# A change to a kernel

A Trainium2 kernel in raw Bass. Each change is traced through the code before it is run; then its result is given, and at the end why.

## The inputs

The reference program's inputs, by name, type and shape:

~~~text
x: float32 [2, 128, 256]
ctx_2048: float32 [2, 2048, 256]
mask_BxS2_bk0: bool [2, 2048]
L0_attn_in_proj_w: float32 [256, 1024]
L0_attn_conv_w: float32 [512, 1, 4]
L0_attn_conv_b: float32 [512]
L0_attn_x_proj_w: float32 [512, 160]
L0_attn_dt_proj_w: float32 [128, 512]
L0_attn_dt_proj_b: float32 [512]
L0_attn_out_proj_w: float32 [512, 256]
L0_attn_A_log: float32 [512, 16]
L0_attn_D_param: float32 [512]
L0_ffn_gate_w: float32 [16, 256]
L0_ffn_w13: float32 [16, 352, 256]
L0_ffn_w2: float32 [16, 256, 176]
L0_ffn_sw13: float32 [704, 256]
L0_ffn_sw2: float32 [256, 352]
~~~

## The kernel

This version passes the check below. Parts that the changes do not touch are left out, as marked.

~~~python
from contextlib import ExitStack
import concourse.bass as bass
from concourse import mybir
F32 = mybir.dt.float32
F32R = mybir.dt.float32r
BF16 = mybir.dt.bfloat16
U8 = mybir.dt.uint8
ALU = mybir.AluOpType
ACT = mybir.ActivationFunctionType
AX = mybir.AxisListType
def build(nc, x, ctx_t, ctx_n, mask, in_w, chan, rows, x_w, dt_w, out_w, gate_w, w13, w2, bc_rows, out):
    P = 128
    B, T, D = x.shape
    KEYS = ctx_n.shape[1]
    KD = D // P
    KB = KEYS // 512
    C = out_w.shape[0]
    CT = C // P
    R = dt_w.shape[0]
    N = (x_w.shape[1] - R) // 2
    TAPS = 4
    E = gate_w.shape[1]
    PAIRS = w13.shape[0]
    I = w13.shape[3] // 2
    TOPK = 6
    HC = [(0, P), (P, P), (2 * P, 2 * I - 2 * P)]
    SCALE = float(D) ** -0.5
    LN_EPS, RMS_EPS = 1e-5, 1e-6
    MASKED = -1e30
    QUARTERS = 4
    with ExitStack() as ctx:
        def sb(name, shape, dt=F32):
            return ctx.enter_context(nc.sbuf_tensor(name, shape, dt))
        def psum(name, shape, dt=F32):
            return ctx.enter_context(nc.psum_tensor(name, shape, dt))
        def sem(name):
            return ctx.enter_context(nc.semaphore(name))
# ... lines 38 to 41 left out
        in_ps = work[:, 0:2].rearrange("p a k -> p (a k)")
        def y_ps(b, lo, hi):
            if lo == CT - 1:
                return work[:, 0, lo * P:hi * P] if b else xt_ps[:, 0:P]
            return (work[:, 2] if b else tok_ps)[:, lo * P:hi * P]
        def sc_ps(b, j):
            return acc_ps[:, :] if b and j == KB - 1 else work[:, (3, 2, 4)[j] if b else j, :]
        def ro_ps(b):
            return work[:, 3, 0:D] if b else tok_ps[:, 0:D]
        conv_ps = xt_ps
        def z_ps(b):
            return work[:, 2] if b else tok_ps
        def z_tiles(b):
            return z_ps(b).rearrange("p (c t) -> p c t", c=CT)
        def yT_ps(b, lo, hi):
            if not b and lo:
                return xt_ps[:, P:2 * P]
            return work[:, 1 if b else 3, lo * P:hi * P]
        def op_ps(b):
            return work[:, 2, 0:D] if b else tok_ps[:, D:2 * D]
        def xT_ps(l, b):
            return work[:, 1, 0:D] if l == 2 and b else xt_ps[:, 0:D]
        def lg_ps(b):
            return work[:, 2, D:D + E] if b else xt_ps[:, D:D + E]
        def gu_ps(k):
            return work[:, (3, 5, 4)[k % 3]]
        xp_ps = xt_ps[:, D:D + R + 2 * N]
        h_ps = acc_ps
        gate_ps = tr_ps
        dtT_ps = tr_ps[:, 0:T]
        bcT_ps = acc_ps[0:2 * N, 0:T]
        w13_len = PAIRS * KD * 4 * I
        w2_len = PAIRS * 3 * D
        big = sb("big", [P, w13_len + w2_len])
        ctx_len = KD * KEYS
        def ctxT_sb(b):
            return big[:, 2 * b * ctx_len:(2 * b + 1) * ctx_len].rearrange("p (c k) -> p c k", c=KD)
        def ctxN_sb(b):
            return big[:, (2 * b + 1) * ctx_len:(2 * b + 2) * ctx_len].rearrange("p (c d) -> p c d", d=D)
        def w13_sb(p):
            n = KD * 4 * I
            return big[:, p * n:(p + 1) * n].rearrange("p (c e i) -> p c e i", c=KD, e=2)
        def w2_off(p):
            return w13_len + (PAIRS - 1 - p) * 3 * D
        def w2_sb(p):
            return big[:, w2_off(p):w2_off(p) + 3 * D].rearrange("p (c d) -> p c d", c=3)
# ... lines 88 to 92 left out
        NCH = TAPS + 2 + N
        CONV_PE = (CT // 2, CT)
# ... lines 95 to 104 left out
        x_sb = sb("x_sb", [P, B, D])
# ... lines 106 to 109 left out
        mv = sb("mv", [P, B, 3, 2])
        ve = sb("ve", [P, B, 3])
        rstd = sb("rstd", [P, B, 3])
        xn_sb = sb("xn_sb", [P, B, D])
        xT_sb = sb("xT_sb", [P, B, KD, T])
        probs = sb("probs", [P, 2, KEYS])
        p_sb = probs[:, 0, :]
        pT_sb = probs[:, 1, :].rearrange("p (c t) -> p c t", t=T)
        bc0 = sb("bc0", [P, 2 * N * T])
        bc_sb = [bc0[:, :], probs[:, :, :].rearrange("p a k -> p (a k)")]
        mx4 = sb("mx4", [P, B, KB])
        mx = sb("mx", [P, B])
        mxa = sb("mxa", [P, 1])
        nma = sb("nma", [P, 1])
        fa = sb("fa", [P, 1])
        sab = sb("sab", [P, 2])
        rva = sb("rva", [P, 1])
        nm = sb("nm", [P, B])
        valid = sb("valid", [P, B])
        sum4 = sb("sum4", [P, B, KB])
        rsum = sb("rsum", [P, B])
        rinv = sb("rinv", [P, B])
        rvalid = sb("rvalid", [P, B])
# ... lines 133 to 148 left out
        NH = N // 2
        with ExitStack() as scan_room:
            dA = scan_room.enter_context(nc.sbuf_tensor("dA", [P, 4, NH, T], F32))
            st = scan_room.enter_context(nc.sbuf_tensor("st", [P, 4, NH, T], F32))
# ... lines 153 to 158 left out
        mask_u8 = st[0:1, 0:2].rearrange("p k n t -> p (k n t)")[:, 0:B * KEYS // 4].bitcast(U8)
# ... lines 160 to 165 left out
        mask_sb = st[0:1, 2:4].rearrange("p k n t -> p (k n t)").bitcast(BF16)
# ... lines 167 to 181 left out
        ld_mask, ld_inw, ld_chan, ld_rows = sem("ld_mask"), sem("ld_inw"), sem("ld_chan"), sem("ld_rows")
        ld_xw, ld_dtw, ld_outw, ld_gw = sem("ld_xw"), sem("ld_dtw"), sem("ld_outw"), sem("ld_gw")
        ld_ctxT = [[sem(f"ld_ctxT{b}{j}") for j in range(KB)] for b in range(B)]
        ld_ctxN = [[sem(f"ld_ctxN{b}{j}") for j in range(2)] for b in range(B)]
        ld_ffn = [sem(f"ld_ffn{p}") for p in range(PAIRS)]
        ld_x = [sem(f"ld_x{b}") for b in range(B)]
        ld_bc = [[sem(f"ld_bc{b}{q}") for q in range(QUARTERS)] for b in range(B)]
        bc_saved, stored = sem("bc_saved"), sem("stored")
        s = {}
        for name in """zeroed ident_ready mask_ready ones_ready consts_ready
                half_ready A_exp A_ready pads_ready dA0_ready
                diag_ready
                scores_ready max4_done max_done nm_ready valid_ready probs_ready pT_psum pT_act pT_dve
                readout_ready sum_done rinv_done rvalid_ready x1_ready
                h_ready gate_ready hpad_ready taps_ready half_ident_ready conv_ready tanh_h u_ready tanh_g sg_ready
                xp_ready ss_ready sse_ready rr_ready dtn_ready bcn_ready
                dtT_psum dtT_ready bcT_psum bcT_ready z_psum abs_ready e_ready w_ready nc_ready
                ln_ready q_ready dt_ready dtu_ready y_psum
                dA_ready dBu_ready scan_done mulC_done yg_ready yT_psum yT_ready
# ... lines 201 to 206 left out
        bn_done, var_ready, ve_ready = sem("bn_done"), sem("var_ready"), sem("ve_ready")
        rstd_ready, xn_ready, xT_psum, xT_ready = sem("rstd_ready"), sem("xn_ready"), sem("xT_psum"), sem("xT_ready")
        Y_PARTS = [(0, 0, CT - 1), (0, CT - 1, CT), (1, 0, CT - 1), (1, CT - 1, CT)]
        def pT_copied(eng, b, j):
            eng.wait_ge(s["pT_dve" if j < KB // 2 else "pT_act"], KB // 2 * b + j % (KB // 2) + 1)
        QUARTER = N // 2 * T
        DT_PARTS = (slice(0, 1), slice(1, CT))
        def w13_flat(p):
            return big[:, p * n13:(p + 1) * n13]
        def gate_up_used(eng, k):
            if k < 2 * PAIRS:
                eng.wait_ge(s["t1_ready"], k + 1)
                eng.wait_ge(s["up_ready"], k + 1)
            else:
                eng.wait_ge(s["hf_ready"], k - 2 * PAIRS + 1)
        def gate_used(eng, k):
            if k < 2 * PAIRS:
                eng.wait_ge(s["prod_ready"], k // 2 + 1)
            else:
                eng.wait_ge(s["hf_ready"], k - 2 * PAIRS + 1)
        block = ctx.enter_context(nc.Block())
        @block.sync
        def _(sp):
            def load_ctx(b):
                src = ctx_t[b].rearrange("(c p) k -> p c k", p=P)
                for j in range(KB):
                    sp.dma_start(ctxT_sb(b)[:, :, j * 512:(j + 1) * 512],
                                 src[:, :, j * 512:(j + 1) * 512]).then_inc(ld_ctxT[b][j], 16)
                nat = ctx_n[b].rearrange("(c p) d -> p c d", p=P)
                half = KEYS // P // 2
                for j in range(2):
                    sp.dma_start(ctxN_sb(b)[:, j * half:(j + 1) * half, :],
                                 nat[:, j * half:(j + 1) * half, :]).then_inc(ld_ctxN[b][j], 16)
            sp.dma_start(x_sb[:, 0, :], x[0]).then_inc(ld_x[0], 16)
            sp.dma_start(mask_u8[:, :], mask).then_inc(ld_mask, 16)
            load_ctx(0)
            sp.dma_start(x_sb[:, 1, :], x[1]).then_inc(ld_x[1], 16)
            sp.dma_start(inw_sb[:, :, :], in_w.rearrange("(c p) n -> p c n", p=P)).then_inc(ld_inw, 16)
            sp.dma_start(chan_sb[:, :, :], chan).then_inc(ld_chan, 16)
            sp.dma_start(rows_sb[:, :, :], rows.rearrange("a c p -> c a p")).then_inc(ld_rows, 16)
            sp.dma_start(xw_sb[:, :, :], x_w.rearrange("(c p) n -> p c n", p=P)).then_inc(ld_xw, 16)
            sp.dma_start(dtw_sb[:, :], dt_w).then_inc(ld_dtw, 16)
            load_ctx(1)
            sp.dma_start(outw_sb[:, :, :], out_w.rearrange("(c p) n -> p c n", p=P)).then_inc(ld_outw, 16)
            sp.dma_start(gw_sb[:, :, :], gate_w.rearrange("(c p) n -> p c n", p=P)).then_inc(ld_gw, 16)
            def load_w13(p):
                sp.dma_start(w13_sb(p), w13[p].rearrange("(c k) e i -> k c e i", k=P)).then_inc(ld_ffn[p], 16)
            def load_w2(p):
                rows = w2[p * 2 * I:(p + 1) * 2 * I, :]
                sp.dma_start(w2_sb(p)[:, 0:2, :],
                             rows[0:2 * P, :].rearrange("(c k) d -> k c d", k=P)).then_inc(ld_ffn[p], 16)
                sp.dma_start(w2_sb(p)[0:HC[2][1], 2, :], rows[2 * P:2 * I, :]).then_inc(ld_ffn[p], 16)
            def spread_bc(b):
                sp.wait_ge(s["bcT_ready"], b + 1)
                sp.dma_start(bc_rows[b].rearrange("a h (n t) -> (a h n) t", t=T), bcT[:, b, :]).then_inc(bc_saved, 16)
                sp.wait_ge(bc_saved, 16 * (b + 1))
                for q in range(QUARTERS):
                    sp.dma_start(bc_sb[b][:, q * QUARTER:(q + 1) * QUARTER],
                                 bc_rows[b, q // 2, q % 2:q % 2 + 1, :].to_broadcast([P, QUARTER])).then_inc(ld_bc[b][q], 16)
            spread_bc(0)
            sp.wait_ge(s["readout_ready"], 1)
            n13 = KD * 4 * I
            early = [p for p in range(PAIRS) if (p + 1) * n13 <= 2 * ctx_len]
            early2 = [p for p in range(PAIRS) if w2_off(p) >= 4 * ctx_len]
            for p in early:
                load_w13(p)
                if p in early2:
                    load_w2(p)
            sp.wait_ge(s["readout_ready"], 2)
            for p in range(PAIRS):
                if p not in early:
                    load_w13(p)
                if p not in early2 or p not in early:
                    load_w2(p)
            spread_bc(1)
            for b in range(B):
                sp.wait_ge(s["fin_ready"], b + 1)
                sp.dma_start(out[b], fin_sb[:, b, :]).then_inc(stored, 16)
            sp.wait_ge(stored, 16 * B)
        @block.gpsimd
        def _(pool):
            g = nc.gpsimd
            def identity():
                g.memset(ident[:, :], 0.0).then_inc(s["zeroed"], 1)
                pool.wait_ge(s["zeroed"], 1)
                g.affine_select(out=ident[:, :], in_=ident[:, :], compare_op=ALU.not_equal, fill=1.0, base=0,
                                pattern=[[-1, P]], channel_multiplier=1).then_inc(s["ident_ready"], 1)
                g.memset(neghalf[:, :], -0.5).then_inc(s["consts_ready"], 1)
                pool.wait_ge(s["consts_ready"], 1)
            def rsqrt_var(l, b):
                pool.wait_ge(var_ready, B * l + b + 1)
                g.tensor_scalar(ve[:, b, l:l + 1], mv[:, b, l, 1:2], LN_EPS, None, ALU.add).then_inc(ve_ready, 1)
                pool.wait_ge(ve_ready, B * l + b + 1)
                g.tensor_tensor(rstd[:, b, l:l + 1], ve[:, b, l:l + 1], neghalf[:, 0:1],
                                ALU.pow).then_inc(rstd_ready, 1)
            def rsqrt_rms(b):
                pool.wait_ge(s["ss_ready"], 3 * (b + 1))
                g.tensor_scalar(sse[:, b, :], ss[:, b, :], RMS_EPS, None, ALU.add).then_inc(s["sse_ready"], 1)
                pool.wait_ge(s["sse_ready"], b + 1)
                g.tensor_tensor(rr[:, b, :], sse[:, b, :], neghalf[:, :], ALU.pow).then_inc(s["rr_ready"], 1)
            def make_taps(k):
                pool.wait_ge(s["half_ready"], 1)
                lo, hi = CT // 2 * k, CT // 2 * (k + 1)
                n = TAPS * (hi - lo)
                g.tensor_tensor(taps[:, lo:hi].rearrange("p c k q -> p (c k) q"),
                                ident[:, :].unsqueeze(1).to_broadcast([P, n, P]),
                                half_sb[:, lo:hi, :].rearrange("p c k -> p (c k)").unsqueeze(2).to_broadcast([P, n, P]),
                                ALU.mult).then_inc(s["taps_ready"], 1)
# ... lines 315 to 323 left out
            def low(p):
                pool.wait_ge(s["hi_ready"], p + 1)
                if p == 0:
                    pool.wait_ge(s["y_psum"], 4 * CT)
                if p >= 2:
                    pool.wait_ge(s["gu_ready"], 2 * (PAIRS + p - 2) + 2)
                g.tensor_tensor(w13_lo[:, p % 2, n13 // 2:n13], w13_flat(p)[:, n13 // 2:n13], w13_hi[:, p % 3, n13 // 2:n13].bitcast(F32),
                                ALU.subtract).then_inc(s["lo_pool"], 1)
            def product(p):
                pool.wait_ge(s["t1_ready"], 2 * p + 2)
                pool.wait_ge(s["up_ready"], 2 * p + 2)
                if p >= 3:
                    pool.wait_ge(s["tr_ready"], p - 2)
                k = 2 * p % 4
                g.tensor_tensor(h0_sb[:, p % 3].rearrange("p (e i) -> p e i", e=2), tg[:, k:k + 2, :],
                                up_w[:, k:k + 2, :], ALU.mult).then_inc(s["prod_ready"], 1)
# ... lines 340 to 383 left out
        def _(act):
            a = nc.scalar
            def xT_copy(l, b):
                act.wait_ge(xT_psum, B * l + b + 1)
                a.copy(xT_sb[:, b].rearrange("p c t -> p (c t)"), xT_ps(l, b)).then_inc(xT_ready, 1)
            def softmax_exp(b, lo, hi):
                first = not b and lo < KB // 2
                if first:
                    act.wait_ge(s["nma_ready"], 1)
                else:
                    act.wait_ge(s["nm_ready"], b + 1)
                for j in range(lo, hi):
                    a.activation(p_sb[:, j * 512:(j + 1) * 512], sc_ps(b, j), ACT.Exp,
                                 bias=nma[:, :] if first else nm[:, b:b + 1], scale=SCALE, accum_out=sum4[:, b, j:j + 1]).then_inc(s["probs_ready"], 1)
            def rescale():
                act.wait_ge(s["nm_ready"], 1)
                act.wait_ge(s["maxa_done"], 1)
                a.activation(fa[:, :], mxa[:, :], ACT.Exp, bias=nm[:, 0:1], scale=SCALE).then_inc(s["fa_ready"], 1)
            def pT_copy(b, j):
                act.wait_ge(s["pT_psum"], KB * b + j + 1)
                a.copy(probs[:, 1, j * 512:(j + 1) * 512], sc_ps(b, j)).then_inc(s["pT_act"], 1)
            def gate_tanh(b):
                if b:
                    act.wait_ge(s["dt_ready"], 2 * b)
                act.wait_ge(s["gate_ready"], b + 1)
                a.activation(thg[:, :, :].rearrange("p c t -> p (c t)"), gate_ps[:, :], ACT.Tanh,
                             scale=0.5).then_inc(s["tanh_g"], 1)
            def hpad_copy(b):
                if b:
# ... lines 413 to 430 left out
            def squares(b):
                act.wait_ge(s["xp_ready"], b + 1)
                for k, (lo, n) in enumerate([(0, R), (R, N), (R + N, N)]):
                    a.activation(z_sb[:, k, 0:n], xp_ps[:, lo:lo + n], ACT.Square, scale=float(n) ** -0.5,
                                 accum_out=ss[:, b, k:k + 1]).then_inc(s["ss_ready"], 1)
            def softplus_exp(b):
                act.wait_ge(s["z_psum"], b + 1)
                a.activation(th[:, :, :], z_tiles(b), ACT.Abs).then_inc(s["abs_ready"], 1)
                act.wait_ge(s["abs_ready"], b + 1)
                a.activation(thg[:, :, :], th[:, :, :], ACT.Exp, scale=-1.0).then_inc(s["e_ready"], 1)
            def softplus_ln(b):
                act.wait_ge(s["w_ready"], b + 1)
                for part in DT_PARTS:
                    a.activation(th[:, part, :], cg[:, part, :], ACT.Ln).then_inc(s["ln_ready"], 1)
            def decay_rates():
                act.wait_ge(ld_chan, 16)
                a.activation(negA_sb[:, :, :], chan_sb[:, :, TAPS + 2:NCH], ACT.Exp).then_inc(s["A_exp"], 1)
            def load_exp():
                a.preload_act_table(ACT.Exp)
# ... lines 450 to 463 left out
            def gate_exp(b):
                act.wait_ge(s["nlg_ready"], b + 1)
                a.activation(ex[:, :], lg_ps(b), ACT.Exp, bias=nlg[:, b:b + 1],
                             accum_out=exs[:, :]).then_inc(s["ex_ready"], 1)
            def ffn_tanh(b, p, *es):
                for e in es or range(2):
# ... lines 470 to 489 left out
            def x_high():
                act.wait_ge(xT_ready, 2 * B + 2)
                a.copy(x_hi[:, :], xT_sb[:, 1].rearrange("p c t -> p (c t)")).then_inc(s["x_hi_ready"], 1)
            def yT_copy(q):
                b, lo, hi = Y_PARTS[q]
                act.wait_ge(s["yT_psum"], q + 1)
                a.copy(u_sb[:, b, lo:hi].rearrange("p c t -> p (c t)"), yT_ps(b, lo, hi)).then_inc(s["yT_ready"], 1)
            def hT_copy(b, p):
                k = PAIRS * b + p
                act.wait_ge(s["tr_ready"], k + 1)
                if k >= 2:
                    act.wait_ge(s["w2_done"], k - 1)
                a.copy(hT[:, k % 2, 0:2 * P], tr_ps[:, 0:2 * P]).then_inc(s["hT_ready"], 1)
                m = HC[2][1]
                a.copy(hT[0:m, k % 2, 2 * P:3 * P], tr_ps[0:m, 2 * P:3 * P]).then_inc(s["hT_ready"], 1)
# ... lines 505 to 621 left out
        def _(dve):
            v = nc.vector
            def ln_stats(l, b, src):
                if l == 0:
                    dve.wait_ge(ld_x[b], 16)
                v.bn_stats(stats[:, b, l, :], src).then_inc(bn_done, 1)
                dve.wait_ge(bn_done, B * l + b + 1)
                v.bn_aggr(mv[:, b, l, :], stats[:, b, l, :]).then_inc(var_ready, 1)
            def ln_apply(l, b, src):
                if l:
                    dve.wait_ge(xT_psum, B * (l - 1) + b + 1)
                dve.wait_ge(rstd_ready, B * l + b + 1)
                v.tensor_scalar(xn_sb[:, b, :], src, mv[:, b, l, 0:1], rstd[:, b, l:l + 1],
                                ALU.subtract, ALU.mult).then_inc(xn_ready, 1)
            def norm1(b):
                ln_apply(1, b, x1_sb[:, b, :])
            def norm2(b):
                ln_apply(2, b, x2_sb[:, b, :])
            def bank_max(b, j):
                dve.wait_ge(s["scores_ready"], KB * b + j + 1)
                v.reduce_max(mx4[:, b, j:j + 1], sc_ps(b, j), AX.X).then_inc(s["max4_done"], 1)
            def group_max():
                dve.wait_ge(s["max4_done"], KB // 2)
                v.reduce_max(mxa[:, :], mx4[:, 0, 0:KB // 2], AX.X).then_inc(s["maxa_done"], 1)
                dve.wait_ge(s["maxa_done"], 1)
                v.tensor_scalar(nma[:, :], mxa[:, :], -SCALE, None, ALU.mult).then_inc(s["nma_ready"], 1)
            def row_max(b):
                dve.wait_ge(s["max4_done"], KB * (b + 1))
                v.reduce_max(mx[:, b:b + 1], mx4[:, b, :], AX.X).then_inc(s["max_done"], 1)
                dve.wait_ge(s["max_done"], b + 1)
                v.tensor_scalar(nm[:, b:b + 1], mx[:, b:b + 1], -SCALE, None, ALU.mult).then_inc(s["nm_ready"], 1)
                v.tensor_scalar(valid[:, b:b + 1], mx[:, b:b + 1], 0.1 * MASKED, None,
                                ALU.is_gt).then_inc(s["valid_ready"], 1)
            def pT_copy(b, j):
                dve.wait_ge(s["pT_psum"], KB * b + j + 1)
                v.tensor_copy(probs[:, 1, j * 512:(j + 1) * 512], sc_ps(b, j)).then_inc(s["pT_dve"], 1)
            def attn_sums(b):
                dve.wait_ge(s["probs_ready"], KB * (b + 1))
                if b:
                    v.reduce_sum(rsum[:, b:b + 1], sum4[:, b, :], AX.X).then_inc(s["sum_done"], 1)
                else:
                    v.reduce_sum(sab[:, :], sum4[:, b, :].rearrange("p (g j) -> p g j", g=2), AX.X).then_inc(s["sum2_done"], 1)
                    dve.wait_ge(s["sum2_done"], 1)
                    dve.wait_ge(s["fa_ready"], 1)
                    v.scalar_tensor_tensor(out=rsum[:, 0:1], in0=sab[:, 0:1], scalar=fa[:, 0:1], in1=sab[:, 1:2],
                                           op0=ALU.mult, op1=ALU.add).then_inc(s["sum_done"], 1)
                dve.wait_ge(s["sum_done"], b + 1)
                v.reciprocal(rinv[:, b:b + 1], rsum[:, b:b + 1]).then_inc(s["rinv_done"], 1)
                dve.wait_ge(s["rinv_done"], b + 1)
                dve.wait_ge(s["valid_ready"], b + 1)
                v.tensor_tensor(rvalid[:, b:b + 1], rinv[:, b:b + 1], valid[:, b:b + 1],
                                ALU.mult).then_inc(s["rvalid_ready"], 1)
            def half_residual():
                dve.wait_ge(s["rvalid_ready"], 1)
                v.tensor_tensor(rva[:, :], rvalid[:, 0:1], fa[:, :], ALU.mult).then_inc(s["rva_ready"], 1)
                dve.wait_ge(s["rva_ready"], 1)
                dve.wait_ge(s["readout_a"], 1)
                v.scalar_tensor_tensor(out=x1_sb[:, 0, :], in0=tr_ps[:, 0:D], scalar=rva[:, 0:1],
                                       in1=x_sb[:, 0, :], op0=ALU.mult, op1=ALU.add).then_inc(s["x1_half"], 1)
            def residual1(b):
                if not b:
                    dve.wait_ge(s["x1_half"], 1)
                dve.wait_ge(s["readout_ready"], b + 1)
                dve.wait_ge(s["rvalid_ready"], b + 1)
                v.scalar_tensor_tensor(out=x1_sb[:, b, :], in0=ro_ps(b), scalar=rvalid[:, b:b + 1],
                                       in1=x_sb[:, b, :] if b else x1_sb[:, b, :], op0=ALU.mult,
                                       op1=ALU.add).then_inc(s["x1_ready"], 1)
                dve.wait_ge(s["x1_ready"], b + 1)
                ln_stats(1, b, x1_sb[:, b, :])
            def gate_sum(b):
                dve.wait_ge(s["tanh_g"], b + 1)
                v.scalar_tensor_tensor(out=sg_sb[:, b].rearrange("p c t -> p (c t)"),
                                       in0=thg[:, :, :].rearrange("p c t -> p (c t)"), scalar=1.0,
                                       in1=gate_ps[:, :], op0=ALU.add, op1=ALU.mult).then_inc(s["sg_ready"], 1)
            def conv_half():
                n = CONV_PE[0]
# ... lines 698 to 703 left out
                for k in range(TAPS):
                    for i in range(n, CT):
                        if k:
                            dve.wait_ge(s["tap_done"], (CT - n) * (k - 1) + i - n + 1)
                            v.scalar_tensor_tensor(out=cg[:, i, :], in0=hpad[:, i, k:k + T], scalar=half_sb[:, i, k:k + 1],
                                                   in1=cg[:, i, :], op0=ALU.mult, op1=ALU.add).then_inc(s["tap_done"], 1)
                        else:
                            v.tensor_scalar(cg[:, i, :], hpad[:, i, 0:T], half_sb[:, i, 0:1], half_b[:, i:i + 1],
                                            ALU.mult, ALU.add).then_inc(s["tap_done"], 1)
            def silu_h(b, part):
                n = CONV_PE[b]
                dve.wait_ge(s["tanh_h"], 2 * b + part + 1)
                if part:
                    v.scalar_tensor_tensor(out=u_sb[:, b, n:CT], in0=th[:, n:CT, :], scalar=1.0, in1=cg[:, n:CT, :],
                                           op0=ALU.add, op1=ALU.mult).then_inc(s["u_ready"], 1)
                    return
                v.scalar_tensor_tensor(out=u_sb[:, b, 0:n].rearrange("p c t -> p (c t)"),
                                       in0=th[:, 0:n, :].rearrange("p c t -> p (c t)"), scalar=1.0,
                                       in1=conv_ps[:, 0:n * T], op0=ALU.add, op1=ALU.mult).then_inc(s["u_ready"], 1)
            def normed(b):
                dve.wait_ge(s["rr_ready"], b + 1)
                v.tensor_scalar(dtn[:, :], xp_ps[:, 0:R], rr[:, b, 0:1], None, ALU.mult)\
                    .then_inc(s["dtn_ready"], 1)
                v.tensor_tensor(bcn[:, :, :], xp_ps[:, R:R + 2 * N].rearrange("p (a n) -> p a n", a=2),
                                rr[:, b, 1:3].unsqueeze(2).to_broadcast([P, 2, N]),
                                ALU.mult).then_inc(s["bcn_ready"], 1)
            def dtT_copy(b):
                dve.wait_ge(s["dtT_psum"], b + 1)
                v.tensor_copy(dtT[:, :], dtT_ps).then_inc(s["dtT_ready"], 1)
            def bcT_copy(b):
                dve.wait_ge(s["bcT_psum"], b + 1)
                v.tensor_copy(bcT[:, b, :], bcT_ps).then_inc(s["bcT_ready"], 1)
            def softplus_w(b):
                dve.wait_ge(s["e_ready"], b + 1)
                v.tensor_scalar(cg[:, :, :], thg[:, :, :], 1.0, None, ALU.add).then_inc(s["w_ready"], 1)
            def softplus_rounding(b):
                dve.wait_ge(s["w_ready"], b + 1)
                v.scalar_tensor_tensor(out=thg[:, :, :], in0=cg[:, :, :], scalar=-1.0, in1=thg[:, :, :],
                                       op0=ALU.add, op1=ALU.subtract).then_inc(s["nc_ready"], 1)
            def softplus_base(b):
                dve.wait_ge(s["nc_ready"], b + 1)
                v.scalar_tensor_tensor(out=z_sb[:, :, :], in0=z_tiles(b), scalar=0.0, in1=thg[:, :, :],
                                       op0=ALU.max, op1=ALU.subtract).then_inc(s["q_ready"], 1)
            def softplus_dt(b, k):
                dve.wait_ge(s["q_ready"], b + 1)
                dve.wait_ge(s["ln_ready"], 2 * b + k + 1)
                part = DT_PARTS[k]
                v.tensor_tensor(dt_sb[:, b, part], z_sb[:, part, :], th[:, part, :], ALU.add)\
                    .then_inc(s["dt_ready"], 1)
            def softplus_dtu(b, k):
                dve.wait_ge(s["dt_ready"], 2 * b + k + 1)
                part = DT_PARTS[k]
                v.tensor_tensor(dtu_sb[:, b, part], dt_sb[:, b, part], u_sb[:, b, part], ALU.mult)\
                    .then_inc(s["dtu_ready"], 1)
# ... lines 758 to 779 left out
            def times_c_last(b):
                m = 2 * CT * (b + 1) - 1
                flat = st[:, m % 4].rearrange("p n t -> p (n t)")
                dve.wait_ge(s["scan_done"], m + 1)
                dve.wait_ge(ld_bc[b][3], 16)
                v.tensor_tensor(flat, flat, bc_sb[b][:, (N + NH) * T:2 * N * T], ALU.mult).then_inc(s["mulC_dve"], 1)
            def gated(q):
                b, lo, hi = Y_PARTS[q]
                dve.wait_ge(s["y_psum"], 2 * (CT * b + hi))
                dve.wait_ge(s["sg_ready"], b + 1)
                sg = sg_sb[:, b].rearrange("p c t -> p (c t)")[:, lo * P:hi * P]
                v.scalar_tensor_tensor(out=sg, in0=y_ps(b, lo, hi), scalar=0.5, in1=sg,
                                       op0=ALU.mult, op1=ALU.mult).then_inc(s["yg_ready"], 1)
            def residual2(b):
                dve.wait_ge(s["op_ready"], b + 1)
                v.tensor_tensor(x2_sb[:, b, :], op_ps(b), x1_sb[:, b, :], ALU.add).then_inc(s["x2_ready"], 1)
                dve.wait_ge(s["x2_ready"], b + 1)
                ln_stats(2, b, x2_sb[:, b, :])
            def route(b):
# ... lines 799 to 801 left out
                dve.wait_ge(s["lg_ready"], b + 1)
                v.tensor_reduce(nlg[:, b:b + 1], lg_ps(b), AX.X, ALU.max, negate=True).then_inc(s["nlg_ready"], 1)
                dve.wait_ge(s["ex_ready"], b + 1)
                v.reciprocal(exr[:, :], exs[:, :]).then_inc(s["exr_ready"], 1)
                dve.wait_ge(s["exr_ready"], b + 1)
                v.tensor_scalar(sc[:, 0:E], ex[:, :], exr[:, 0:1], None, ALU.mult).then_inc(s["sc_ready"], 1)
                dve.wait_ge(s["sc_ready"], b + 1)
                v.max(v8[:, :], sc[:, :]).then_inc(s["v8_ready"], 1)
                dve.wait_ge(s["v8_ready"], b + 1)
                v.reduce_sum(tks[:, :], v8[:, 0:TOPK], AX.X).then_inc(s["tks_ready"], 1)
                v.tensor_copy(v8[:, TOPK:8], sc[:, E:E + 2]).then_inc(s["v8s_ready"], 1)
                dve.wait_ge(s["v8s_ready"], b + 1)
                v.match_replace(out=rep[:, :], in_to_replace=v8[:, :], in_values=sc[:, :],
                                imm_value=0.0).then_inc(s["rep_ready"], 1)
                dve.wait_ge(s["tks_ready"], b + 1)
                v.tensor_scalar(tke[:, :], tks[:, :], 1e-20, None, ALU.add).then_inc(s["tke_ready"], 1)
                dve.wait_ge(s["tke_ready"], b + 1)
                v.reciprocal(tkr[:, :], tke[:, :]).then_inc(s["tkr_ready"], 1)
                dve.wait_ge(s["rep_ready"], b + 1)
                v.tensor_tensor(chosen[:, :], sc[:, 0:E], rep[:, 0:E], ALU.subtract).then_inc(s["chosen_ready"], 1)
                dve.wait_ge(s["chosen_ready"], b + 1)
                dve.wait_ge(s["tkr_ready"], b + 1)
                v.tensor_scalar(cw[:, b, 0:E], chosen[:, :], tkr[:, 0:1], 0.5, ALU.mult, ALU.mult)\
                    .then_inc(s["cw_ready"], 1)
            def twice_silu(k):
                dve.wait_ge(s["tg_ready"], k + 1)
                if k < 2 * PAIRS:
                    dve.wait_ge(s["up_ready"], k + 1)
                v.scalar_tensor_tensor(out=tg[:, k % 4, :], in0=tg[:, k % 4, :], scalar=1.0,
                                       in1=gu_ps(k)[:, 0:I], op0=ALU.add, op1=ALU.mult)\
                    .then_inc(s["t1_ready"], 1)
            def low(p):
                dve.wait_ge(s["hi_ready"], p + 1)
                if p == 0:
                    dve.wait_ge(s["y_psum"], 4 * CT)
                if p >= 2:
                    dve.wait_ge(s["gu_ready"], 2 * (PAIRS + p - 2) + 2)
                v.tensor_tensor(w13_lo[:, p % 2, 0:n13 // 2], w13_flat(p)[:, 0:n13 // 2], w13_hi[:, p % 3, 0:n13 // 2].bitcast(F32),
                                ALU.subtract).then_inc(s["lo_dve"], 1)
            def x_low():
                dve.wait_ge(s["x_hi_ready"], 1)
                v.tensor_tensor(x_lo[:, :], xT_sb[:, 1].rearrange("p c t -> p (c t)"), x_hi[:, :].bitcast(F32),
                                ALU.subtract).then_inc(s["x_lo_ready"], 1)
            def ffn_h(p):
                if p == 0:
# ... lines 847 to 854 left out
                    v.scalar_tensor_tensor(out=h_sb[:, p % 2, e * I:(e + 1) * I], in0=tg[:, k % 4, :],
                                           scalar=cw[:, 1, 2 * p + e:2 * p + e + 1],
                                           in1=gu_ps(k)[:, I:2 * I], op0=ALU.mult, op1=ALU.mult)\
                        .then_inc(s["hf_ready"], 1)
            def finish(b):
                dve.wait_ge(s["w2_done"], PAIRS * (b + 1))
                v.tensor_tensor(fin_sb[:, b, :], acc_ps[:, b * D:(b + 1) * D], x2_sb[:, b, :],
                                ALU.add).then_inc(s["fin_ready"], 1)
            def constants():
                v.memset(ones_bf[:, :], 1.0).then_inc(s["ones_ready"], 1)
                v.memset(hpad[:, :, 0:TAPS - 1], 0.0).then_inc(s["pads_ready"], 1)
                for k in range(4):
                    v.memset(dA[:, k, :, 0:1], 0.0).then_inc(s["dA0_ready"], 1)
                v.memset(cw[:, :, E:E + 2], 0.5).then_inc(s["cw_const"], 1)
                v.memset(sc[:, E:E + 1], -1.0).then_inc(s["sentinel"], 1)
                v.memset(sc[:, E + 1:E + 2], -2.0).then_inc(s["sentinel"], 1)
            def mask_row(b):
                dve.wait_ge(ld_mask, 16)
                v.tensor_scalar(mask_sb[:, b * KEYS:(b + 1) * KEYS], mask_u8[:, b * KEYS:(b + 1) * KEYS],
                                1.0, -MASKED, ALU.subtract, ALU.mult).then_inc(s["mask_ready"], 1)
            def identity_copies():
                dve.wait_ge(s["ident_ready"], 1)
                v.tensor_scalar(half_ident[:, :], ident[0:CT, 0:CT], 0.5, None, ALU.mult)\
                    .then_inc(s["half_ident_ready"], 1)
            def negate_rates():
                dve.wait_ge(s["A_exp"], 1)
                v.tensor_scalar(negA_sb[:, :, :], negA_sb[:, :, :], -1.0, None, ALU.mult).then_inc(s["A_ready"], 1)
            def half_taps():
                dve.wait_ge(ld_chan, 16)
                v.tensor_scalar(half_sb[:, :, :], chan_sb[:, :, 0:TAPS], 0.5, None, ALU.mult)\
                    .then_inc(s["half_ready"], 1)
                v.tensor_scalar(half_b[:, :], chan_sb[:, :, TAPS], 0.5, None, ALU.mult).then_inc(s["half_ready"], 1)
            def diagonal_D():
                dve.wait_ge(ld_chan, 16)
                dve.wait_ge(s["ident_ready"], 1)
                v.tensor_tensor(diag_D[:, :, :], ident[:, :].unsqueeze(1).to_broadcast([P, CT, P]),
                                chan_sb[:, :, TAPS + 1:TAPS + 2].to_broadcast([P, CT, P]),
                                ALU.mult).then_inc(s["diag_ready"], 1)
            ln_stats(0, 0, x_sb[:, 0, :])
            constants()
            mask_row(0)
            ln_apply(0, 0, x_sb[:, 0, :])
            bank_max(0, 0)
            bank_max(0, 1)
            group_max()
            bank_max(0, 2)
            pT_copy(0, 0)
            pT_copy(0, 1)
            bank_max(0, 3)
            row_max(0)
            ln_stats(0, 1, x_sb[:, 1, :])
            identity_copies()
            diagonal_D()
            ln_apply(0, 1, x_sb[:, 1, :])
            mask_row(1)
            attn_sums(0)
            half_residual()
            residual1(0)
            norm1(0)
            half_taps()
            conv_half()
            silu_h(0, 0)
            silu_h(0, 1)
            bank_max(1, 0)
# ... lines 919 to 1035 left out
        def _(pe):
            t_ = nc.tensor
            def warm_up(n, rhs, bank):
                pe.wait_ge(s["ident_ready"], 1)
                for _ in range(n):
                    t_.matmul(bank[:, 0:rhs.shape[-1]], ident[:, :], rhs, start=True, stop=True)
            def xT(l, b):
                pe.wait_ge(xn_ready, B * l + b + 1)
                if l == 0 and b == 0:
                    pe.wait_ge(s["ident_ready"], 1)
                if l == 2 and b == 0:
                    pe.wait_ge(s["dtn_ready"], B)
                    pe.wait_ge(s["bcn_ready"], B)
                for c in range(KD):
                    last = t_.transpose(xT_ps(l, b)[:, c * P:(c + 1) * P], xn_sb[:, b, c * P:(c + 1) * P], ident[:, :])
                last.then_inc(xT_psum, 1)
            def mask_bias(b, j):
                if j == 0:
                    pe.wait_ge(s["mask_ready"], b + 1)
                    pe.wait_ge(s["ones_ready"], 1)
                if b and j < 2:
                    pT_copied(pe, 0, (3, 2)[j])
                elif b and j == 2:
                    pe.wait_ge(s["bcn_ready"], 1)
                elif b:
                    pe.wait_ge(s["bcT_ready"], 1)
                lo = b * KEYS + j * 512
                t_.matmul(sc_ps(b, j), ones_bf[:, :], mask_sb[:, lo:lo + 512], start=True, stop=False)
            def scores(b, j):
                if j == 0:
                    pe.wait_ge(xT_ready, b + 1)
                pe.wait_ge(ld_ctxT[b][j], 16)
                for c in range(KD):
                    last = t_.matmul(sc_ps(b, j), xT_sb[:, b, c, :], ctxT_sb(b)[:, c, j * 512:(j + 1) * 512],
                                     start=False, stop=(c == KD - 1))
                last.then_inc(s["scores_ready"], 1)
            def transposes(b, j):
                pe.wait_ge(s["probs_ready"], KB * b + j + 1)
                for c in range(4):
                    lo = j * 512 + c * P
                    last = t_.transpose(sc_ps(b, j)[:, c * P:(c + 1) * P], p_sb[:, lo:lo + P], ident[:, :])
                last.then_inc(s["pT_psum"], 1)
            def readout(b, c0, n):
# ... lines 1079 to 1139 left out
            def turn_dt(b):
                pe.wait_ge(s["dtn_ready"], b + 1)
                pe.wait_ge(s["sg_ready"], b + 1)
                t_.transpose(dtT_ps, dtn[:, :], ident[:, :]).then_inc(s["dtT_psum"], 1)
            def turn_bc(b):
                pe.wait_ge(s["bcn_ready"], b + 1)
                pe.wait_ge(s["hpad_ready"], b + 1)
                t_.transpose(bcT_ps, bcn[:, :, :].rearrange("p a n -> p (a n)"), ident[:, :]).then_inc(s["bcT_psum"], 1)
            def dt_bias(b):
                pe.wait_ge(s["x1_ready"], b + 1)
                if not b:
                    pe.wait_ge(s["hpad_dve"], 1)
                pe.wait_ge(ld_rows, 16)
                t_.matmul(z_ps(b).rearrange("p (c t) -> p c t", c=CT), rows_sb[:, 1, :], tile_rows, start=True, stop=False)
            def dt_proj(b):
                pe.wait_ge(s["dtT_ready"], b + 1)
                pe.wait_ge(ld_dtw, 16)
                for i in range(CT):
                    last = t_.matmul(z_ps(b)[:, i * T:(i + 1) * T], dtw_sb[:, i * P:(i + 1) * P], dtT[:, :],
                                     start=False, stop=(i == CT - 1))
                last.then_inc(s["z_psum"], 1)
# ... lines 1161 to 1201 left out
            def router(b):
                pe.wait_ge(xT_ready, 2 * B + b + 1)
                pe.wait_ge(ld_gw, 16)
                for c in range(KD):
                    last = t_.matmul(lg_ps(b), xT_sb[:, b, c, :], gw_sb[:, c, :], start=(c == 0), stop=(c == KD - 1))
                last.then_inc(s["lg_ready"], 1)
# ... lines 1208 to 1249 left out
                    pe.wait_ge(s["fin_ready"], b)
                elif p == 0:
                    pe.wait_ge(s["bcT_ready"], B)
                for c, (lo, m) in enumerate(HC):
                    last = t_.matmul(acc_ps[:, b * D:(b + 1) * D], hT[0:m, k % 2, c * P:(c + 1) * P],
                                     w2_sb(p)[0:m, c, :], start=(p == 0 and c == 0),
                                     stop=(p == PAIRS - 1 and c == 2))
                last.then_inc(s["w2_done"], 1)
            warm_up(9, ident[:, :], acc_ps)
            mask_bias(0, 0)
            mask_bias(0, 1)
            xT(0, 0)
            mask_bias(0, 3)
            scores(0, 0)
            mask_bias(0, 2)
            scores(0, 1)
            scores(0, 2)
            transposes(0, 0)
            transposes(0, 1)
            scores(0, 3)
            readout(0, 0, 2)
            readout(0, 2, 2)
            readout(0, 4, 2)
            transposes(0, 2)
# ... lines 1274 to 1412 left out
def kernel(**inputs):
# ... lines 1414 to 1417 left out
    C = a["L0_attn_out_proj_w"].shape[0]
    chan = np.concatenate([a["L0_attn_conv_w"][:, 0, :], a["L0_attn_conv_b"][:, None], a["L0_attn_D_param"][:, None],
                           a["L0_attn_A_log"]], axis=1)
    rows = np.stack([a["L0_attn_conv_b"], a["L0_attn_dt_proj_b"]]).reshape(2, C // 128, 128)
    chan = chan.reshape(C // 128, 128, -1).transpose(1, 0, 2)
    E, I2, D = a["L0_ffn_w13"].shape
    I = I2 // 2
    sw13 = a["L0_ffn_sw13"].reshape(2, 2, I, D).transpose(1, 0, 2, 3).reshape(2, I2, D)
    w13 = np.concatenate([a["L0_ffn_w13"], sw13], axis=0).reshape(-1, 2, I2, D).transpose(0, 3, 1, 2)
    w2 = np.concatenate([a["L0_ffn_w2"].transpose(0, 2, 1).reshape(-1, D), a["L0_ffn_sw2"].T], axis=0)
    arrays = {
        "x": a["x"], "ctx_t": a["ctx_2048"].transpose(0, 2, 1), "ctx_n": a["ctx_2048"],
        "mask": a["mask_BxS2_bk0"].reshape(1, -1), "in_w": a["L0_attn_in_proj_w"], "chan": chan, "rows": rows,
        "x_w": a["L0_attn_x_proj_w"], "dt_w": a["L0_attn_dt_proj_w"], "out_w": a["L0_attn_out_proj_w"],
        "gate_w": a["L0_ffn_gate_w"].T, "w13": w13, "w2": w2,
    }
    arrays = {k: np.ascontiguousarray(v) for k, v in arrays.items()}
    nc = bacc.Bacc("TRN2", target_bir_lowering=False, num_devices=1)
    args = [nc.dram_tensor(f"in_{k}", v.shape, mybir.dt.from_np(v.dtype), kind="ExternalInput").ap()
            for k, v in arrays.items()]
    out = nc.dram_tensor("out_0", a["x"].shape, F32, kind="ExternalOutput").ap()
    bc_rows = nc.dram_tensor("bc_rows", (2, 2, 2, 8 * 128), F32, kind="Internal").ap()
# ... lines 1440 to 1443 left out
~~~

## The check

Each version is built for the chip and then run in the instruction-level simulator with its race detector on. The run must end, and the outputs must be finite and agree with the reference within bounds. A version can fail by a data race, a semaphore race, a deadlock, NaN or inf, wrong values, a read of memory that it has not written, or a refusal by the build. The simulator fills memory that was never written with NaN and refuses most reads of bytes that still belong to an earlier tile.

## Change 1, to the kernel above

~~~diff
--- before.py
+++ after.py
@@ -75,7 +75,7 @@
         big = sb("big", [P, w13_len + w2_len])
         ctx_len = KD * KEYS
         def ctxT_sb(b):
-            return big[:, 2 * b * ctx_len:(2 * b + 1) * ctx_len].rearrange("p (c k) -> p c k", c=KD)
+            return big[:, 2 * b * ctx_len:(2 * b + 1) * ctx_len].rearrange("p (j c k) -> p j c k", j=KB, c=KD)
         def ctxN_sb(b):
             return big[:, (2 * b + 1) * ctx_len:(2 * b + 2) * ctx_len].rearrange("p (c d) -> p c d", d=D)
         def w13_sb(p):
@@ -228,10 +228,8 @@
         @block.sync
         def _(sp):
             def load_ctx(b):
-                src = ctx_t[b].rearrange("(c p) k -> p c k", p=P)
                 for j in range(KB):
-                    sp.dma_start(ctxT_sb(b)[:, :, j * 512:(j + 1) * 512],
-                                 src[:, :, j * 512:(j + 1) * 512]).then_inc(ld_ctxT[b][j], 16)
+                    sp.dma_start(ctxT_sb(b)[:, j], ctx_t[b, j]).then_inc(ld_ctxT[b][j], 16)
                 nat = ctx_n[b].rearrange("(c p) d -> p c d", p=P)
                 half = KEYS // P // 2
                 for j in range(2):
@@ -295,7 +293,11 @@
                 pool.wait_ge(s["consts_ready"], 1)
             def rsqrt_var(l, b):
                 pool.wait_ge(var_ready, B * l + b + 1)
-                g.tensor_scalar(ve[:, b, l:l + 1], mv[:, b, l, 1:2], LN_EPS, None, ALU.add).then_inc(ve_ready, 1)
+                if l == 0:
+                    g.tensor_scalar(ve[:, b, l:l + 1], mv[:, b, l, 1:2], LN_EPS, float(D), ALU.add,
+                                    ALU.mult).then_inc(ve_ready, 1)
+                else:
+                    g.tensor_scalar(ve[:, b, l:l + 1], mv[:, b, l, 1:2], LN_EPS, None, ALU.add).then_inc(ve_ready, 1)
                 pool.wait_ge(ve_ready, B * l + b + 1)
                 g.tensor_tensor(rstd[:, b, l:l + 1], ve[:, b, l:l + 1], neghalf[:, 0:1],
                                 ALU.pow).then_inc(rstd_ready, 1)
@@ -394,11 +396,11 @@
                     act.wait_ge(s["nm_ready"], b + 1)
                 for j in range(lo, hi):
                     a.activation(p_sb[:, j * 512:(j + 1) * 512], sc_ps(b, j), ACT.Exp,
-                                 bias=nma[:, :] if first else nm[:, b:b + 1], scale=SCALE, accum_out=sum4[:, b, j:j + 1]).then_inc(s["probs_ready"], 1)
+                                 bias=nma[:, :] if first else nm[:, b:b + 1], scale=rstd[:, b, 0:1], accum_out=sum4[:, b, j:j + 1]).then_inc(s["probs_ready"], 1)
             def rescale():
                 act.wait_ge(s["nm_ready"], 1)
                 act.wait_ge(s["maxa_done"], 1)
-                a.activation(fa[:, :], mxa[:, :], ACT.Exp, bias=nm[:, 0:1], scale=SCALE).then_inc(s["fa_ready"], 1)
+                a.activation(fa[:, :], mxa[:, :], ACT.Exp, bias=nm[:, 0:1], scale=rstd[:, 0, 0:1]).then_inc(s["fa_ready"], 1)
             def pT_copy(b, j):
                 act.wait_ge(s["pT_psum"], KB * b + j + 1)
                 a.copy(probs[:, 1, j * 512:(j + 1) * 512], sc_ps(b, j)).then_inc(s["pT_act"], 1)
@@ -633,6 +635,9 @@
                 dve.wait_ge(rstd_ready, B * l + b + 1)
                 v.tensor_scalar(xn_sb[:, b, :], src, mv[:, b, l, 0:1], rstd[:, b, l:l + 1],
                                 ALU.subtract, ALU.mult).then_inc(xn_ready, 1)
+            def centre0(b):
+                dve.wait_ge(var_ready, b + 1)
+                v.tensor_scalar(xn_sb[:, b, :], x_sb[:, b, :], mv[:, b, 0, 0:1], None, ALU.subtract).then_inc(xn_ready, 1)
             def norm1(b):
                 ln_apply(1, b, x1_sb[:, b, :])
             def norm2(b):
@@ -644,12 +649,15 @@
                 dve.wait_ge(s["max4_done"], KB // 2)
                 v.reduce_max(mxa[:, :], mx4[:, 0, 0:KB // 2], AX.X).then_inc(s["maxa_done"], 1)
                 dve.wait_ge(s["maxa_done"], 1)
-                v.tensor_scalar(nma[:, :], mxa[:, :], -SCALE, None, ALU.mult).then_inc(s["nma_ready"], 1)
+                dve.wait_ge(rstd_ready, 1)
+                v.tensor_scalar(nma[:, :], mxa[:, :], rstd[:, 0, 0:1], -1.0, ALU.mult, ALU.mult).then_inc(s["nma_ready"], 1)
             def row_max(b):
                 dve.wait_ge(s["max4_done"], KB * (b + 1))
                 v.reduce_max(mx[:, b:b + 1], mx4[:, b, :], AX.X).then_inc(s["max_done"], 1)
                 dve.wait_ge(s["max_done"], b + 1)
-                v.tensor_scalar(nm[:, b:b + 1], mx[:, b:b + 1], -SCALE, None, ALU.mult).then_inc(s["nm_ready"], 1)
+                dve.wait_ge(rstd_ready, b + 1)
+                v.tensor_scalar(nm[:, b:b + 1], mx[:, b:b + 1], rstd[:, b, 0:1], -1.0, ALU.mult,
+                                ALU.mult).then_inc(s["nm_ready"], 1)
                 v.tensor_scalar(valid[:, b:b + 1], mx[:, b:b + 1], 0.1 * MASKED, None,
                                 ALU.is_gt).then_inc(s["valid_ready"], 1)
             def pT_copy(b, j):
@@ -868,9 +876,9 @@
                 v.memset(cw[:, :, E:E + 2], 0.5).then_inc(s["cw_const"], 1)
                 v.memset(sc[:, E:E + 1], -1.0).then_inc(s["sentinel"], 1)
                 v.memset(sc[:, E + 1:E + 2], -2.0).then_inc(s["sentinel"], 1)
-            def mask_row(b):
+            def mask_row(b, lo, hi):
                 dve.wait_ge(ld_mask, 16)
-                v.tensor_scalar(mask_sb[:, b * KEYS:(b + 1) * KEYS], mask_u8[:, b * KEYS:(b + 1) * KEYS],
+                v.tensor_scalar(mask_sb[:, b * KEYS + lo:b * KEYS + hi], mask_u8[:, b * KEYS + lo:b * KEYS + hi],
                                 1.0, -MASKED, ALU.subtract, ALU.mult).then_inc(s["mask_ready"], 1)
             def identity_copies():
                 dve.wait_ge(s["ident_ready"], 1)
@@ -891,9 +899,10 @@
                                 chan_sb[:, :, TAPS + 1:TAPS + 2].to_broadcast([P, CT, P]),
                                 ALU.mult).then_inc(s["diag_ready"], 1)
             ln_stats(0, 0, x_sb[:, 0, :])
+            centre0(0)
             constants()
-            mask_row(0)
-            ln_apply(0, 0, x_sb[:, 0, :])
+            mask_row(0, 0, KEYS // 2)
+            mask_row(0, KEYS // 2, KEYS)
             bank_max(0, 0)
             bank_max(0, 1)
             group_max()
@@ -905,8 +914,8 @@
             ln_stats(0, 1, x_sb[:, 1, :])
             identity_copies()
             diagonal_D()
-            ln_apply(0, 1, x_sb[:, 1, :])
-            mask_row(1)
+            centre0(1)
+            mask_row(1, 0, KEYS)
             attn_sums(0)
             half_residual()
             residual1(0)
@@ -1050,8 +1059,9 @@
                     last = t_.transpose(xT_ps(l, b)[:, c * P:(c + 1) * P], xn_sb[:, b, c * P:(c + 1) * P], ident[:, :])
                 last.then_inc(xT_psum, 1)
             def mask_bias(b, j):
+                if b == 0 and j == KB // 2 or j == 0:
+                    pe.wait_ge(s["mask_ready"], 3 if b else 1 + j // (KB // 2))
                 if j == 0:
-                    pe.wait_ge(s["mask_ready"], b + 1)
                     pe.wait_ge(s["ones_ready"], 1)
                 if b and j < 2:
                     pT_copied(pe, 0, (3, 2)[j])
@@ -1066,7 +1076,7 @@
                     pe.wait_ge(xT_ready, b + 1)
                 pe.wait_ge(ld_ctxT[b][j], 16)
                 for c in range(KD):
-                    last = t_.matmul(sc_ps(b, j), xT_sb[:, b, c, :], ctxT_sb(b)[:, c, j * 512:(j + 1) * 512],
+                    last = t_.matmul(sc_ps(b, j), xT_sb[:, b, c, :], ctxT_sb(b)[:, j, c, :],
                                      start=False, stop=(c == KD - 1))
                 last.then_inc(s["scores_ready"], 1)
             def transposes(b, j):
@@ -1256,12 +1266,12 @@
                                      stop=(p == PAIRS - 1 and c == 2))
                 last.then_inc(s["w2_done"], 1)
             warm_up(9, ident[:, :], acc_ps)
+            xT(0, 0)
             mask_bias(0, 0)
             mask_bias(0, 1)
-            xT(0, 0)
+            mask_bias(0, 2)
+            scores(0, 0)
             mask_bias(0, 3)
-            scores(0, 0)
-            mask_bias(0, 2)
             scores(0, 1)
             scores(0, 2)
             transposes(0, 0)
@@ -1425,8 +1435,10 @@
     sw13 = a["L0_ffn_sw13"].reshape(2, 2, I, D).transpose(1, 0, 2, 3).reshape(2, I2, D)
     w13 = np.concatenate([a["L0_ffn_w13"], sw13], axis=0).reshape(-1, 2, I2, D).transpose(0, 3, 1, 2)
     w2 = np.concatenate([a["L0_ffn_w2"].transpose(0, 2, 1).reshape(-1, D), a["L0_ffn_sw2"].T], axis=0)
+    n_b, n_keys, n_d = a["ctx_2048"].shape
+    ctx_t = a["ctx_2048"].reshape(n_b, n_keys // 512, 512, n_d // 128, 128).transpose(0, 1, 4, 3, 2)
     arrays = {
-        "x": a["x"], "ctx_t": a["ctx_2048"].transpose(0, 2, 1), "ctx_n": a["ctx_2048"],
+        "x": a["x"], "ctx_t": ctx_t, "ctx_n": a["ctx_2048"],
         "mask": a["mask_BxS2_bk0"].reshape(1, -1), "in_w": a["L0_attn_in_proj_w"], "chan": chan, "rows": rows,
         "x_w": a["L0_attn_x_proj_w"], "dt_w": a["L0_attn_dt_proj_w"], "out_w": a["L0_attn_out_proj_w"],
         "gate_w": a["L0_ffn_gate_w"].T, "w13": w13, "w2": w2,
~~~

### Trace

1. The hunks, in order:
   - `ctxT_sb` becomes `[P, KB, KD, 512]` over the same bytes of `big`.
   - `load_ctx` copies `ctx_t[b, j]` whole, on the same `ld_ctxT[b][j]`.
   - `rsqrt_var` for l == 0 multiplies by `float(D)`, touching `ve` and `rstd`.
   - `softmax_exp` and `rescale` take `scale=rstd[:, b, 0:1]`.
   - `centre0` writes `xn_sb` with no rstd factor and increments `xn_ready`.
   - `group_max` and `row_max` use `rstd` and gain waits on `rstd_ready`.
   - `mask_row` takes a range, giving three increments of `mask_ready` in all.
   - The DVE order changes: `centre0(0)` comes before `constants`, and the mask row is split.
   - `mask_bias` has new waits, and `scores` has a new index.
   - The PE order changes: `xT(0, 0)` comes first, then the biases 0, 1, 2.
   - The host `ctx_t` becomes five-dimensional.

2. Context layout. Do device and host agree? The host reshapes to (b, j, 512, c, 128) and transposes by (0,1,4,3,2), giving (b, j, 128, c, 512). Element [b,j,p,c,k] is ctx[b, 512j+k, 128c+p]. The old view `"(c p) k -> p c k"` put the same value at [p, c, 512j+k]. `ctxT_sb(b)[:, j]` is [128, KD, 512] and matches `ctx_t[b, j]`. `ctx_len = KD * KEYS = KB * KD * 512`, so the region does not grow. `scores` reads `[:, j, c, :]`: for j=0, c=0 this is columns 0..511 of the region, for j=2, c=1 it is (2·KD+1)·512 onward, and for j=3 with the last c it ends exactly at `ctx_len`. The host array is made contiguous before the DRAM tensor takes its shape.

3. Ordering of those bytes. The writer of block j increments `ld_ctxT[b][j]` by 16, and `scores` waits for 16 on that same semaphore before reading block j only. Each semaphore serves one DMA, so the shared-semaphore hazard in the Trainium skill's DMA page does not arise. The later FFN loads still follow `readout_ready`. The body of `readout` is left out, but the bytes they overwrite as a whole are unchanged. Closed.

4. Algebra of the scale. The old score was SCALE·rstd·(x−mean)·ctx. Now `ve = (var + LN_EPS) * D`, and the pow of −0.5 gives rstd·D^−0.5. PSUM holds (x−mean)·ctx plus mask, and exp multiplies by that factor. Query rows lie on partitions in `sc_ps`, because `xT_sb[:, b, c, :]` is stationary with T columns. A per-partition scale therefore picks the right token. `nma = mxa * rstd * -1` and `nm = mx * rstd * -1` agree with it, and `fa` becomes exp(scale·(mxa−mx)). Later layers keep the old branch, and `rstd` is indexed by l. `half_residual` and `residual1` use the sums and `fa`, which carry no score scale. The body of `in_proj` is left out; the printed readers of the layer 0 `xT_sb` are the scores.

5. Can ACT read `rstd` before Pool writes it? ACT has no direct wait. `softmax_exp(0, ...)` for early banks waits `nma_ready` ≥ 1, and DVE issues that producer after `dve.wait_ge(rstd_ready, 1)`. Later banks and `rescale` wait `nm_ready` ≥ 1, whose producer also follows `rstd_ready` ≥ 1. For b = 1, `nm_ready` ≥ 2 follows `rstd_ready` ≥ 2. Pool increments `rstd_ready` with the write itself, at values B·l+b+1 = 1 and 2. The chain is complete, and no later write names `rstd[:, b, 0]`. Closed.

6. `centre0`. Its operands are x_sb, mv and xn_sb. `ln_stats(0, b)` waits `ld_x[b]` earlier on the same queue. `mv` comes from `bn_aggr`, which increments `var_ready`, and `centre0` waits `var_ready` ≥ b+1. That also meets the Vector page's warning that a same-engine read of a [P,1] result needs a semaphore. `xn_sb[:, b]` has its first write here, and the layer 1 write waits on `xT_psum`. Pool reads `mv` at the same time, but both are reads. `xn_ready` gets 1 and 2 as before.

7. What did the removed `rstd_ready` wait in `ln_apply(0, 0)` protect? The next increment of `var_ready` could reach 2 while Pool still waits for 1. `ln_stats(0, 1)` sits after `row_max(0)`, which now waits `rstd_ready` ≥ 1, so Pool has passed its first wait. For batch 1, the third `var_ready` increment comes from `residual1(0)`, possibly before Pool passes its wait for 2. All increments come from DVE in order, and Pool's threshold 2 can only be reached by `bn_aggr` of (0,1). The data is therefore complete at that threshold, and the later write goes to `mv[:, 0, 1]`, other bytes. Closed.

8. Mask counts. KB = 4 and increments come in the order batch 0 first half (1), second half (2), batch 1 (3). In `mask_bias`, (0,0) waits 1 and (0,1) reads columns 512..1023, inside the first half. (0,2) waits 1 + 2//2 = 2, and (0,3) follows on PE in order. (1,0) waits 3. The condition `b == 0 and j == KB // 2 or j == 0` parses as intended. The ranges 0..1023, 1024..2047 and 2048..4095 tile `mask_sb`. `ones_ready` is still waited at j = 0. A hidden waiter on `mask_ready` with the value 2 cannot be examined; the printed waiters fit.

9. PE order and banks. `xT(0, 0)` writes `xt_ps`, while biases for b = 0 write `work` banks 0..3 and warm-up writes `acc_ps`. Each of the four banks has its own start=True bias before its scores: banks 0, 1, 2 before `scores(0, 0)`, bank 3 before `scores(0, 3)`. The PSUM page's zero region is one bank, so no group clears another. All `mask_bias` calls for b = 0 precede their scores.

10. Could the new order form a cycle? After `warm_up`, PE waits first for `xn_ready` 1. DVE supplies it after `ld_x[0]`, needing nothing from PE, then runs constants and both mask halves before the first `bank_max`. `group_max` needs `rstd_ready` 1 from Pool, whose wait is `var_ready` 1. Pool's call order is left out, but the earlier code needed the same `rstd_ready` 1 even before any scores, and `rstd_ready` 2 before `row_max(1)`. The new requirements come later. No cycle.

11. Operand legality. Scale as a [P,1] fp32 SBUF pointer beside a [P,1] bias is allowed by the ScalarE page. DVE `tensor_scalar` with one pointer and an immediate is the form used by `cw`. Pool's operands are all in SBUF.

12. Numerics at the mask. Masked entries give about −1e30·scale, whose exp is 0 beside any live key. `valid` compares raw `mx` with −1e29, untouched by scaling. Suspicion: with a fully masked half, −1e30·rstd is not an exact product, as it would be for a power-of-two SCALE. A fused multiply-add could then leave a residue near 1e21 against the rounded `nma`, and exp could be inf. With separate rounding the two cancel exactly. This needs 1024 consecutive masked keys in batch 0 or a fully masked batch, and no printed line shows such data. It remains a data-dependent risk.

13. Weighing. No ordering, layout or count fault was found. The riskiest new access is ACT's read of `rstd` as scale, closed by `dve.wait_ge(rstd_ready, ...)` before the producers of `nma_ready` and `nm_ready`. The remaining doubt is the fully masked case of step 12, which would show as NaN or inf. A pass is forecast.

Verdict before the run: it passes the check (chance of passing: 84 in 100).

### Result

The version produced NaN or inf.

~~~text
NonfiniteError: dt.float32@work_set:[[3072, 128], [1, 512]]_acted has 37376 nonfinite elements, 57.03125%
~~~

## Trying a fix

Step 12 found it. In `work_set`, 3072 is six banks of 512 columns; 37376/512 = 73 complete rows, or 57.03125% of 128. That fits `softmax_exp` on a fully masked bank whose -1e30 product leaves positive residues. `MASKED` must keep them small, in `rescale` too.

~~~diff
--- before.py
+++ after.py
@@ -27,5 +27,5 @@
     SCALE = float(D) ** -0.5
     LN_EPS, RMS_EPS = 1e-5, 1e-6
-    MASKED = -1e30
+    MASKED = -1e6
     QUARTERS = 4
     with ExitStack() as ctx:
~~~

LN_EPS bounds rstd near 316, so even at a scale near 20 the rounding residue of 1e6 stays around one, and exp and the sums stay finite. Masked keys still underflow beside a live key, and `valid` still separates at -1e5. The risks are very large raw activations, whose scores could approach the mask, a left-out use of `MASKED`, and a second hidden fault. No count, wait or space changes. Chance of passing: 88 in 100.

The patched version passed the check.

The run confirms that `MASKED` of -1e6 removes the nonfinite values; it was not run on a chip. It cures the fault by leaving a small residue, and keeps the whole change. It gives up mask margin: a live row whose raw maximum is not above -1e5 would count as invalid. The message names neither the instruction nor the bank. One fully masked bank is not enough: every key behind the maximum that sets its bias must be masked too, which is the first 1024 keys for `nma` and the whole row for `nm`. "73 complete rows" is inferred from the count, and the scale near 20 rests on D = 256. Uses of `MASKED` in left-out lines were a guess.

## Why change 1 failed

The Trainium skill's ScalarE page says that scale and bias are one fused multiply-add with a single rounding. VectorE has already rounded `nm` or `nma` to fp32, so the exact product inside the exp need not cancel it, and the residue grows with the mask value. Before the change `SCALE` was a constant, likely a power of two, so both products were exact. The fused rounding is measured on trn2, so a chip would be harmed too.

The trace in hindsight. Step 12 found the mechanism and then let it go. It wrote "With separate rounding the two cancel exactly", treating the rounding as open, though the ScalarE page states one fused multiply-add. It also discounted the case because "no printed line shows such data". The printed `valid` test, `0.1 * MASKED` with `ALU.is_gt`, and its product into `rvalid` serve rows whose keys are all masked, so that input is one the kernel is written to handle.

The column ranges such as `acc_ps[:, b * D:(b + 1) * D]` suggest D = 256, which would make `SCALE` 1/16.

Step 4 gave `fa` as exp(scale·(mxa−mx)). That holds in real numbers; with both maxima near -1e30 the same residue can arise there. The smaller mask of the patched version bounds it there as well. Step 13 should have ranked this first.

To carry over. When a softmax scale changes from a constant to a per-row value, work out the fused scale-and-bias for a fully masked group: the bias is rounded before the fused add, so a -1e30 score need not cancel against its own maximum.
